# A change to a kernel

A Trainium2 kernel in raw Bass. Each change is traced through the code before it is run; then its result is given, and at the end why.

## The inputs

From the reference program:

~~~python
kernel_name = 'mk_macaron_d2_jaxref_r8_1d0d26'
~~~

The reference program's inputs, by name, type and shape:

~~~text
L0_attn_x: float32 [8, 512, 128]
L0_attn_W: float32 [256, 128]
L0_ffn_weight: float32 [128, 128]
L0_ffn_bias: float32 [128]
L1_attn_W_in: float32 [128, 512]
L1_attn_conv_w: float32 [256, 1, 4]
L1_attn_conv_b: float32 [256]
L1_attn_W_x: float32 [256, 96]
L1_attn_W_dt: float32 [64, 256]
L1_attn_b_dt: float32 [256]
L1_attn_A_log: float32 [256, 16]
L1_attn_D_param: float32 [256]
L1_attn_W_out: float32 [256, 128]
L1_ffn_Wq: float32 [16, 64, 128]
L1_ffn_Wk: float32 [16, 64, 128]
L1_ffn_Wv: float32 [8, 64, 128]
L1_ffn_Ws: float32 [16, 8, 128]
L1_ffn_Wd: float32 [16, 8, 128]
L1_ffn_Wo: float32 [8, 128, 64]
~~~

## The kernel

This version passes the check below. Parts that the changes do not touch are left out, as marked.

~~~python
from contextlib import ExitStack
import concourse.bass as bass
from concourse import mybir
F32 = mybir.dt.float32
F32R = mybir.dt.float32r
U32 = mybir.dt.uint32
ALU = mybir.AluOpType
ACT = mybir.ActivationFunctionType
X = mybir.AxisListType.X
P = 128
LN_EPS = 1e-5
NEG = -3.0e38
QBLOCK = 32
# ... lines 14 to 16 left out
def macaron_kernel(nc, x, L0_W, L0_w, L0_b, W_in, conv_w, conv_b, W_x, W_dt, b_dt, A_log, D_par,
                   W_out, Wq, Wk, Wv, Ws, Wd, Wo, out):
    B, S, D = x.shape
    J = S // P
    H, DH, _ = Wq.shape
    E = Wv.shape[0]
    DI = conv_w.shape[0]
    HALVES = DI // P
    NS = A_log.shape[1]
    RANK = W_dt.shape[0]
    XD = W_x.shape[1]
    CONV = conv_w.shape[2]
    NQ = D // QBLOCK
    JOBS = 2 * B + 3
    TV = P // E
    TO = P // H
# ... lines 33 to 35 left out
    with ctx:
        def sb(name, shape, dt=F32, at=ctx):
            return at.enter_context(nc.sbuf_tensor(name, shape, dt))
        sems = {}
        def sem(name):
            if name not in sems:
# ... lines 42 to 52 stand in the diff
        pv_d = nc.dram_tensor("pv_d", (S, E * DH), F32).ap()
        mix_d = nc.dram_tensor("mix_d", (S, E * H), F32).ap()
        mix_blocks = nc.dram_tensor("mix_blocks", (TV * (E * GV * TV * H + H),), F32).ap()
# ... lines 56 to 64 left out
        ident = sb("ident", [P, P])
        causal = sb("causal", [P, P])
        pow_half = sb("pow_half", [P, J])
        WkT = sb("WkT", [P, D])
        WvT = sb("WvT", [P, D])
        wdT = sb("wdT", [P, D])
        half_b = sb("half_b", [P, D])
        WqT = sb("WqT", [P, 2, H // 2, P], F32R)
        WkT_ = sb("WkT_", [P, 2, H // 2, P], F32R)
        Wve_split = sb("Wve_split", [P, 2, E * DH], F32R)
        gateT = sb("gateT", [P, 2, H * E])
        WoT = sb("WoT", [P, E // 2, D])
        first_key = sb("first_key", [P, E])
        w_in = sb("w_in", [P, 2 * DI])
        w_conv = sb("w_conv", [P, HALVES, CONV])
        b_conv = sb("b_conv", [P, HALVES])
        w_x = sb("w_x", [P, HALVES, XD])
        w_dt = sb("w_dt", [RANK, DI])
        b_dt_h = sb("b_dt_h", [P, HALVES])
        A_neg = sb("A_neg", [P, HALVES, NS])
        D_sb = sb("D_sb", [P, HALVES])
        w_out = sb("w_out", [P, HALVES, D])
        ln = {"stats": sb("stats", [P, J, 6]), "mv": sb("mv", [P, J, 2]), "var_e": sb("var_e", [P, J]),
              "rstd": sb("rstd", [P, J]), "nrm": sb("nrm", [P, J, D])}
        nrm = ln["nrm"]
        def links(eng, name):
            s, n = sem(name), [0]
            def link(ins):
                n[0] += 1
                ins.then_inc(s, 1)
            def linked():
                eng.wait_ge(s, n[0])
            return link, linked
        def layer_norm(dve, link, linked, xb, k, tag, bufs, part, done=None):
            stats, mv = bufs["stats"], bufs["mv"]
            linked()
            if part == 0:
                for j in range(J):
                    ins = dve.bn_stats(stats[:, j, :], xb[:, j, :])
                link(ins)
            elif part == 1:
                for j in range(J):
                    ins = dve.bn_aggr(mv[:, j, :], stats[:, j, :])
                link(ins)
                linked()
                dve.tensor_scalar(bufs["var_e"][:, :], mv[:, :, 1], LN_EPS, None, ALU.add).then_inc(sem(tag + "_var"), 1)
            else:
                dve.wait_ge(sem(tag + "_rstd"), k + 1)
                for j in range(J):
                    ins = dve.tensor_scalar(bufs["nrm"][:, j, :], xb[:, j, :], mv[:, j, 0:1], bufs["rstd"][:, j:j + 1],
                                            ALU.subtract, ALU.mult)
                if done is None:
                    link(ins)
                else:
                    ins.then_inc(done, 1)
# ... lines 120 to 123 left out
        QUANT_PARTS = 15
        def quantise_part(dve, link, linked, src, q, i, done):
            n = src.shape[1]
            z, p2, mg, t = q["z"][:, 0:n, :], q["p2"][:, 0:n, :], q["mg"][:, 0:n, :], q["t"][:, 0:n, :]
            sc, rs = q["sc"][:, 0:n], q["rs"][:, 0:n]
            def wide(a):
                return a.rearrange("p (n a) -> p n a", a=1).broadcast_to([P, n, QBLOCK])
            linked()
            if i == 0:
                link(dve.tensor_reduce(sc, src, X, ALU.max, apply_absolute_value=True))
            elif i == 1:
                link(dve.tensor_scalar(sc, sc, 1.0 / FP6_MAX, 1e-30, ALU.mult, ALU.max))
            elif i == 2:
                link(dve.reciprocal(rs, sc))
            elif i == 3:
                link(dve.tensor_tensor(z, src, wide(rs), ALU.mult))
            elif i == 4:
                link(dve.tensor_scalar(p2.bitcast(U32), z.bitcast(U32), 0x7F800000, None, ALU.bitwise_and))
            elif i == 5:
                link(dve.tensor_scalar(p2, p2, 1.0, 4.0, ALU.max, ALU.min))
            elif i == 6:
                link(dve.tensor_scalar(mg, p2, ROUND, None, ALU.mult))
            elif i == 7:
                link(dve.tensor_tensor(t, z, mg, ALU.add))
            elif i == 8:
                link(dve.tensor_tensor(t, t, mg, ALU.subtract))
            elif i == 9:
                link(dve.tensor_tensor(mg, t, z, ALU.subtract))
            elif i == 10:
                link(dve.scalar_tensor_tensor(out=mg, in0=mg, scalar=16.0, in1=p2, op0=ALU.mult, op1=ALU.is_ge))
            elif i == 11:
                link(dve.scalar_tensor_tensor(out=mg, in0=mg, scalar=0.125, in1=p2, op0=ALU.mult, op1=ALU.mult))
            elif i == 12:
                link(dve.tensor_tensor(t, t, mg, ALU.subtract))
            elif i == 13:
# ... lines 159 to 259 stand in the diff
        UNITS = H * J
        HALF = 2 * PAIRS
        NB, PROBT = 4, 8
        PW = 2 * DH
# ... lines 264 to 266 left out
        NJ = 2 * B
        ZEROINGS = P * (GV * TV * H + GO * TO * E) // (P * PROBT * S)
        JOB = [(0, 0), (0, 1), (0, 2), (0, 3), (0, 4), (1, 0), (0, 5), (1, 1), (0, 6), (1, 2), (0, 7), (1, 3), (1, 4),
# ... lines 270 to 286 stand in the diff
            "post": [(16 + 4 * c, "omix", c) for c in range(NCO)] + [(47, "out", 0)],
            "prep": [(11, "norm", 0), (15, "gate", 0), (16, "gate", 1)]
# ... lines 289 to 292 left out
            + [(46, "f_att", 0), (60, "f_z", 1), (62, "f_lin", 1)],
            "mamba": [(6, "m_norm", 0)] + [((7, 8, 9, 12)[c], "m_xz", c) for c in range(2 * HALVES)]
# ... lines 295 to 302 stand in the diff
            n_taken[what in BY_DVE] += 1
            full[what, c, n] = k + 1
            taken[what, c, n] = n_taken[what in BY_DVE]
            at_step.setdefault(g, []).append((k, what, c, n))
        LAST = slot(NJ) + 64
        NORM_AT, M_NORM_AT = (7, 8, 10), (2, 3, 5)
# ... lines 309 to 321 stand in the diff
        def by_act(v):
            return v % 2 == 1 or mamba_on(START + v)
# ... lines 324 to 331 left out
        def wait_taken(eng, what, c, n):
            eng.wait_ge(sem("extra_free_dve" if what in BY_DVE else "extra_free"), taken[what, c, n])
# ... lines 334 to 341 left out
        with ExitStack() as ph:
            def t(name, shape, dt=F32):
                return sb("h_" + name, shape, dt, at=ph)
# ... lines 345 to 383 left out
            TRI = J * (J + 1) // 2 * P
# ... lines 385 to 392 left out
            for o, (big, turned, rows_) in enumerate(((f_big, f_turned, f_rows), (ring, wide_b, wide_c))):
                fb = {"prob": packed(big[:, 0:TRI]), "probT": packed(big[:, TRI:2 * TRI]),
# ... lines 395 to 402 left out
            for name, shape in (("x", [P, 2, J, D]),
                                ("xpad", [P, HALVES, CONV - 1 + S]), ("b_rows", [P, 2, S]), ("c_rows", [P, 2, S]),
# ... lines 405 to 411 stand in the diff
                @block.sync
                def _(sp):
                    def v_load(i, p):
                        if p == 0:
                            for o in range(2):
                                sp.wait_ge(sem(f"v_out{o}"), 16 * NCV // 2 * (i + 1))
                        if PAIRS * i + p >= 2:
                            i_, p_ = divmod(PAIRS * i + p - 2, PAIRS)
                            wait_full(sp, "att", 2 * p_ + 1, i_)
# ... lines 421 to 456 left out
                        sp.wait_ge(sem("zeros"), 1)
# ... lines 458 to 506 left out
                    def c_load(b, n):
                        if NS * b + n >= 2:
# ... lines 509 to 514 stand in the diff
                            if kind == "heads":
# ... lines 516 to 522 stand in the diff
                            elif kind == "post":
                                kind_, b = JOB[n]
# ... lines 525 to 529 left out
                                if u == 14:
                                    if n >= 1:
                                        sp.wait_ge(sem("x_out"), 16 * n)
                                    sp.dma_start(x_post[:, :, :], rows(x_in[n])).then_inc(sem("x_post_in"), 16)
# ... lines 534 to 537 left out
                            elif kind == "mamba":
                                if u == 0:
# ... lines 540 to 542 left out
                                    sp.dma_start(mb["x"][:, n % 2, :, :], rows(x_res[n])).then_inc(sem("x_mamba_in"), 16)
# ... lines 544 to 555 left out
                                if u == AT["m_out", 0] + 3:
                                    wait_taken(sp, "m_out", 0, n)
# ... lines 558 to 578 stand in the diff
                                    if u == AT["value", j] + 2:
# ... lines 580 to 587 left out
                                if u == TOP_AT[1] + 2 * TOP_PARTS:
                                    sp.wait_ge(sem("chosen"), 2 * n + 2)
                                    sp.dma_start(rows(mo_d[n]), chosen[:, 1, :, :]).then_inc(sem("mo_out"), 16)
# ... lines 591 to 599 left out
                def _(pool):
                    def drive(b, v):
                        n, h = divmod(v, HALVES)
                        if n == 0:
                            pool.wait_ge(sem("dtx"), b + 1)
                        pool.wait_ge(sem(f"b_in{n % 2}"), 16 * (NS // 2 * b + n // 2 + 1))
                        wait_place_free(pool, b, v)
                        pool.tensor_tensor(mb["scan"][:, (b * UN + v) % NSC, :], mb["xpad"][:, h, CONV - 1:],
                                           mb["b_rows"][:, n % 2, :], ALU.mult).then_inc(sem("drive"), 1)
                    def add(b, v):
                        h = v % HALVES
                        if v > HALVES:
                            pool.wait_ge(sem("summed"), b * (UN - HALVES) + v - HALVES - 1)
# ... lines 613 to 623 stand in the diff
                                for k in range(3):
                                    if u == F_NORM_AT[k][1]:
                                        layer_norm_power(pool, f"f{o}_ln", fbs[o], 3 * m + k)
                            elif kind == "mamba":
                                if u == M_NORM_AT[1]:
                                    layer_norm_power(pool, "m_ln", mb, n)
                                for v in range(UN):
                                    if u == SCAN_AT[v] - 1:
                                        drive(n, v)
                                for v in range(HALVES, UN):
                                    if u == SCAN_AT[v] + 1:
                                        add(n, v)
                            elif kind == "prep":
                                if u == NORM_AT[1]:
                                    layer_norm_power(pool, "ln", ln, n)
                @block.tensor
                def _(pe):
# ... lines 641 to 661 left out
                        ins.then_inc(sem("turned"), 1)
# ... lines 663 to 675 left out
                    def piece(k, what, c, n):
                        if k >= 2:
                            wait_taken(pe, *order[k - 2][1:])
                        bank = ps[:, EB + k % 2, :]
                        if what.startswith("f_"):
                            f, m = front_set(n)
                            fb = fbs[f]
                        if what == "att":
                            ins = attend(bank, n, c)
                        elif what == "back":
                            wait_taken(pe, "att", 2 * c + 1, n)
                            for j in range(J):
                                ins = pe.transpose(bank[:, j * P:(j + 1) * P], attT[:, j * P:(j + 1) * P], ident[:, :])
# ... lines 689 to 694 stand in the diff
                            src = mb["nrm"] if what == "m_norm" else nrm
                            pe.wait_ge(sem("m_normed" if what == "m_norm" else "normed"), n + 1)
                            for j in range(J):
                                ins = pe.transpose(bank[:, j * P:(j + 1) * P], src[:, j, :], ident[:, :])
                        elif what == "gate":
                            wait_taken(pe, "norm", 0, n)
                            for j in (2 * c, 2 * c + 1):
                                ins = pe.matmul(bank[:, j % 2 * 2 * H * E:(j % 2 + 1) * 2 * H * E],
                                                nT[:, j * P:(j + 1) * P],
# ... lines 704 to 709 stand in the diff
                            pe.wait_ge(sem(f"pv2_in{c % 2}"), 16 * (NCV // 2 * n + c // 2 + 1))
                            for g in range(VG):
                                for o in range(2):
                                    at = (2 * g + o) * DH
# ... lines 714 to 722 left out
                        elif what == "out":
                            wait_taken(pe, "omix", NCO - 1, n)
                            for j in range(J):
                                for e in range(E // 2):
                                    ins = pe.matmul(bank[:, j * D:(j + 1) * D], aT[:, e, j * P:(j + 1) * P],
# ... lines 728 to 733 stand in the diff
                            for h in range(HALVES):
                                ins = pe.matmul(bank[0:XD, :], w_x[:, h, :], mb["conv"][:, h, :], start=(h == 0),
# ... lines 736 to 740 left out
                        elif what in ("f_z", "f_norm"):
                            if what == "f_z":
                                pe.wait_ge(sem(f"quantised{f}"), 2 * m + c + 1)
                                src = fb["z"].rearrange("p n b -> p (n b)")
# ... lines 745 to 773 left out
                        else:
                            assert what == "m_out"
                            pe.wait_ge(sem("y_gated"), n + 1)
                            for j in range(J):
                                for h in range(HALVES):
# ... lines 779 to 784 stand in the diff
                            turn_probs(v - 4)
                        if 0 <= v < NJ * UNITS and v % 2 == 0:
# ... lines 787 to 790 left out
                def _(act):
                    def softmax(v):
                        p, j, o = v // 8 % PAIRS, v % 8 // 2, v % 2
                        act.wait_ge(sem("row_max"), v // 2 + 1)
                        if v >= NB:
                            act.wait_ge(sem("turned"), v - NB + 1)
                        act.activation(prob[:, v % NB, :], ps[:, SB + v % 4, :], ACT.Exp, bias=nmax[:, p, j, o:o + 1],
                                       accum_out=den[:, p, j, o:o + 1]).then_inc(sem("prob"), 1)
                    def decay_of(b, v):
# ... lines 800 to 805 stand in the diff
                        act.activation(mb["decay"][:, w % NDC, :], mb["th"][:, h, :], ACT.Exp,
                                       scale=A_neg[:, h, n:n + 1]).then_inc(sem("decay"), 1)
                    def take(k, what, c, n):
                        act.wait_ge(sem("extra_full"), k + 1)
                        bank = ps[:, EB + k % 2, :]
                        if what.startswith("f_"):
                            f, m = front_set(n)
                            fb = fbs[f]
                        if what == "att":
                            if c % 2 == 0 and PAIRS * n + c // 2 >= 1:
                                n_, p_ = divmod(PAIRS * n + c // 2 - 1, PAIRS)
                                wait_full(act, "back", p_, n_)
# ... lines 818 to 823 stand in the diff
                        elif what == "norm":
# ... lines 825 to 858 left out
                        elif what == "m_xz" and c < HALVES:
                            if n >= 1:
                                act.wait_ge(sem("y_gated"), n)
# ... lines 862 to 868 stand in the diff
                            if n >= 1:
# ... lines 870 to 881 left out
                        else:
                            assert what in ("f_score", "f_turn")
# ... lines 884 to 889 stand in the diff
                            w = v - 5
                            act.wait_ge(sem("turned"), w + 1)
                            if w < PROBT:
                                act.wait_ge(sem("zeroed"), 16 * ZEROINGS)
                            if w >= PROBT:
                                n_, a_ = divmod(w // 4 - 2, HALF)
                                wait_full(act, "att", a_, n_)
# ... lines 897 to 921 left out
                def _(dve):
# ... lines 923 to 928 left out
                    def pair_done(i, p):
# ... lines 930 to 936 left out
                        dve.tensor_tensor(
# ... lines 938 to 940 left out
                            ALU.mult).then_inc(sem("extra_free_dve"), 1)
                    def take(k, what, c, n):
                        if what == "back":
                            pair_done(n, c)
# ... lines 945 to 951 stand in the diff
                            ins = dve.scalar_tensor_tensor(out=flat, in0=bank, scalar=0.5, in1=flat, op0=ALU.mult,
# ... lines 953 to 1089 left out
                    def read(b, v):
# ... lines 1091 to 1095 left out
                        dve.tensor_tensor(mb["y"][:, h, :] if n == 0 else place, place, mb["c_rows"][:, n % 2, :],
                                          ALU.mult).then_inc(sem("read"), 1)
                    def gate_y(n):
# ... lines 1099 to 1103 left out
                        link(ins)
                        dve.wait_ge(sem("z_silu"), n + 1)
# ... lines 1106 to 1111 stand in the diff
                            dve.wait_ge(sem("turned"), w + 1)
                            if w < PROBT:
                                dve.wait_ge(sem("zeroed"), 16 * ZEROINGS)
                            if w >= PROBT:
                                n_, a_ = divmod(w // 4 - 2, HALF)
                                wait_full(dve, "att", a_, n_)
                            dve.tensor_copy(probT[:, w % PROBT, :], ps[:, TB + w % 2, :]).then_inc(sem("probT_dve"), 1)
# ... lines 1119 to 1123 left out
                        for kind, n, u in live(g):
                            if kind == "prep":
# ... lines 1126 to 1136 stand in the diff
                                    if TOP_AT[a] <= u < TOP_AT[a] + 2 * TOP_PARTS - 1:
                                        top2(n, a, u - TOP_AT[a])
# ... lines 1139 to 1142 left out
                            elif kind == "mamba":
                                for v_ in range(UN):
                                    if u == SCAN_AT[v_] + 1:
                                        read(n, v_)
                                if u == M_NORM_AT[0]:
# ... lines 1148 to 1154 stand in the diff
                                    layer_norm(dve, link, linked, mb["x"][:, n % 2], n, "m_ln", mb, M_NORM_AT.index(u),
                                               done=sem("m_normed"))
                                if u == CONV_AT:
                                    dve.wait_ge(sem("pad"), 1)
# ... lines 1159 to 1173 left out
                                    dve.tensor_tensor(mb["xpad"][:, :, CONV - 1:], mb["th"], mb["conv"],
                                                      ALU.mult).then_inc(sem("dtx"), 1)
# ... lines 1176 to 1183 left out
def kernel(**inputs):
# ... lines 1185 to 1190 left out
    for name in _INS:
        a = _np.ascontiguousarray(inputs[name])
        arrays[f"in_{name}_dram"] = a
        args.append(nc.dram_tensor(f"in_{name}_dram", a.shape, _mybir.dt.from_np(a.dtype), kind="ExternalInput").ap())
    shape = inputs['L0_attn_x'].shape
    args.append(nc.dram_tensor("out_0_dram", shape, _mybir.dt.float32, kind="ExternalOutput").ap())
# ... lines 1197 to 1199 left out
~~~

## The check

Each version is built for the chip and then run in the instruction-level simulator with its race detector on. The run must end, and the outputs must be finite and agree with the reference within bounds. A version can fail by a data race, a semaphore race, a deadlock, NaN or inf, wrong values, a read of memory that it has not written, or a refusal by the build. The simulator fills memory that was never written with NaN and refuses most reads of bytes that still belong to an earlier tile. The race detector takes semaphore waits and drains, with what follows from them, as order. Queue order serves between TensorE's matmuls and transposes, except in the row-tile case below; on another engine it does not order a compute instruction's write after an earlier compute instruction's read, whatever the distance. It also counts as data races, when nothing orders them, two engines on one PSUM bank and 32-partition quadrant, reads included; two matmuls from different row tiles of one tiling mode into one bank and quadrant; and two Pool instructions in which different Q7 cores both read or both write the same 16 partitions, the cores being counted from each operand's start partition. A wait on an engine's compute instruction covers its earlier compute instructions. Most reads of SBUF or PSUM bytes last written under another tensor's name are refused, padding included.

## Change 1, to the kernel above

~~~diff
--- before.py
+++ after.py
@@ -42,11 +42,6 @@
                 sems[name] = ctx.enter_context(nc.semaphore(name))
             return sems[name]
         ps = ctx.enter_context(nc.psum_tensor("ps", [P, 8, 512], F32))
-        def zero_semaphores():
-            numbers = sorted(s.num for s in sems.values())
-            assert numbers == list(range(numbers[0], numbers[-1] + 1))
-            nc.gpsimd.sem_clear(range(numbers[0], numbers[-1] + 1))
-            nc.all_engine_barrier()
         v_d = nc.dram_tensor("v_d", (JOBS, S, H * DH), F32).ap()
         x_in = nc.dram_tensor("x_in", (JOBS, S, D), F32).ap()
         x_res = nc.dram_tensor("x_res", (B, S, D), F32).ap()
@@ -159,101 +154,6 @@
                 link(dve.tensor_scalar(t, t, -FP6_MAX, FP6_MAX, ALU.max, ALU.min))
             else:
                 dve.tensor_tensor(z, t, wide(sc), ALU.mult).then_inc(done, 1)
-        with ExitStack() as ph:
-            w_raw = {}
-            loads = [
-                ("L0_W", L0_W.rearrange("(a p) c -> p a c", p=P), [P, 2, D]),
-                ("L0_w", L0_w.rearrange("(a p) c -> p a c", p=P), [P, 1, D]),
-                ("Wq", Wq.rearrange("h d c -> (h d) c").rearrange("(a p) c -> p a c", p=P), [P, H * DH // P, D]),
-                ("Wk", Wk.rearrange("h d c -> (h d) c").rearrange("(a p) c -> p a c", p=P), [P, H * DH // P, D]),
-                ("Wv", Wv.rearrange("h d c -> (h d) c").rearrange("(a p) c -> p a c", p=P), [P, E * DH // P, D]),
-                ("Ws", Ws.rearrange("h d c -> (h d) c").rearrange("(a p) c -> p a c", p=P), [P, 1, D]),
-                ("Wd", Wd.rearrange("h d c -> (h d) c").rearrange("(a p) c -> p a c", p=P), [P, 1, D]),
-                ("Wo", Wo.rearrange("e f d -> f e d"), [P, E, DH]),
-            ]
-            for name, _, shape in loads:
-                w_raw[name] = sb("raw_" + name, shape, at=ph)
-            qk_f32 = sb("qk_f32", [P, 2, H // 2, P], at=ph)
-            WveT = sb("WveT", [P, E * DH], at=ph)
-            q0 = {k: sb("q0_" + k, [P, NQ, QBLOCK], at=ph) for k in ("z", "p2", "mg", "t")}
-            q0 |= {k: sb("q0_" + k, [P, NQ], at=ph) for k in ("sc", "rs")}
-            Wo_rows = w_raw["Wo"][:, :, :].rearrange("p (a b) d -> p a (b d)", b=2)
-            turns = [(w_raw["L0_W"][:, 0, :], WkT[:, :]), (w_raw["L0_W"][:, 1, :], WvT[:, :])]
-            turns += [(w_raw["Wv"][:, a, :], WveT[:, a * P:(a + 1) * P]) for a in range(E * DH // P)]
-            turns += [(w_raw["Ws"][:, 0, :], gateT[:, 0, :]), (w_raw["Wd"][:, 0, :], gateT[:, 1, :])]
-            turns += [(Wo_rows[:, a, :], WoT[:, a, :]) for a in range(E // 2)]
-            turns += [(w_raw["Wq"][:, a, :], qk_f32[:, 0, a, :]) for a in range(H // 2)]
-            turns += [(w_raw["Wk"][:, a, :], qk_f32[:, 1, a, :]) for a in range(H // 2)]
-            turns += [(q0["z"][:, :, :].rearrange("p n b -> p (n b)"), wdT[:, :])]
-            with nc.Block() as block:
-                @block.sync
-                def _(sp):
-                    for name, src, _ in loads:
-                        sp.dma_start(w_raw[name][:, :, :], src).then_inc(sem("weights"), 16)
-                    sp.dma_start(w_in[:, :], W_in).then_inc(sem("params"), 16)
-                    sp.dma_start(w_conv[:, :, :], conv_w.rearrange("(s p) a k -> p s (a k)", p=P)).then_inc(sem("params"), 16)
-                    sp.dma_start(w_x[:, :, :], W_x.rearrange("(s p) c -> p s c", p=P)).then_inc(sem("params"), 16)
-                    sp.dma_start(w_dt[:, :], W_dt).then_inc(sem("params"), 16)
-                    sp.dma_start(A_neg[:, :, :], A_log.rearrange("(s p) n -> p s n", p=P)).then_inc(sem("params"), 16)
-                    sp.dma_start(w_out[:, :, :], W_out.rearrange("(s p) c -> p s c", p=P)).then_inc(sem("params"), 16)
-                    with nc.allow_non_contiguous_dma(reason="per-channel vectors, a few hundred elements"):
-                        for dst, src in ((b_conv, conv_b), (b_dt_h, b_dt), (D_sb, D_par)):
-                            sp.dma_start(dst[:, :], src.rearrange("(s p) -> p s", p=P)).then_inc(sem("params"), 16)
-                    sp.dma_start(half_b[:, :], L0_b.rearrange("(a c) -> a c", a=1).broadcast_to([P, D])).then_inc(sem("params"), 16)
-                    sp.wait_ge(sem("params"), 16 * 10)
-                @block.gpsimd
-                def _(pool):
-                    pool.memset(ident[:, :], 0.0).then_inc(sem("fills"), 1)
-                    pool.memset(causal[:, :], 0.0).then_inc(sem("fills"), 1)
-                    pool.memset(pow_half[:, :], -0.5).then_inc(sem("fills"), 1)
-                    for e in range(E):
-                        pool.memset(first_key[:, e:e + 1], float(E - e)).then_inc(sem("fills"), 1)
-                    pool.wait_ge(sem("fills"), 3 + E)
-                    pool.affine_select(out=ident[:, :], in_=ident[:, :], compare_op=ALU.not_equal, fill=1.0,
-                                       base=0, pattern=[[-1, P]], channel_multiplier=1).then_inc(sem("ident"), 1)
-                    pool.affine_select(out=causal[:, :], in_=causal[:, :], compare_op=ALU.is_ge, fill=NEG,
-                                       base=0, pattern=[[-1, P]], channel_multiplier=1).then_inc(sem("masks"), 1)
-                @block.scalar
-                def _(act):
-                    act.wait_ge(sem("params"), 16 * 10)
-                    act.activation(A_neg[:, :, :], A_neg[:, :, :], ACT.Exp).then_inc(sem("A_exp"), 1)
-                    for n, (_, dst) in enumerate(turns):
-                        act.wait_ge(sem("turned"), n + 1)
-                        act.activation(dst, ps[:, n % 2, 0:D], ACT.Copy).then_inc(sem("turn_out"), 1)
-                    act.wait_ge(sem("turn_out"), len(turns))
-                    act.activation(Wve_split[:, 0, :], WveT[:, :], ACT.Copy).then_inc(sem("Wve_hi"), 1)
-                    act.activation(WqT[:, 0, :, :], qk_f32[:, 0, :, :], ACT.Copy,
-                                   scale=DH ** -0.5).then_inc(sem("Wqk_hi"), 1)
-                    act.activation(WkT_[:, 0, :, :], qk_f32[:, 1, :, :], ACT.Copy).then_inc(sem("Wqk_hi"), 1)
-                @block.tensor
-                def _(pe):
-                    pe.wait_ge(sem("weights"), 16 * len(loads))
-                    pe.wait_ge(sem("ident"), 1)
-                    for n, (src, _) in enumerate(turns):
-                        if n >= 2:
-                            pe.wait_ge(sem("turn_out"), n - 1)
-                        if n == len(turns) - 1:
-                            pe.wait_ge(sem("wq_ready"), 1)
-                        pe.transpose(ps[:, n % 2, 0:D], src, ident[:, :]).then_inc(sem("turned"), 1)
-                @block.vector
-                def _(dve):
-                    link, linked = links(dve, "dve_start")
-                    dve.wait_ge(sem("weights"), 16 * len(loads))
-                    for i in range(QUANT_PARTS):
-                        quantise_part(dve, link, linked, w_raw["L0_w"][:, :, :].rearrange("p a (n b) -> p (a n) b", b=QBLOCK),
-                                      q0, i, sem("wq_ready"))
-                    dve.wait_ge(sem("params"), 16 * 10)
-                    dve.tensor_scalar(half_b[:, :], half_b[:, :], 0.5, None, ALU.mult)
-                    dve.tensor_scalar(b_dt_h[:, :], b_dt_h[:, :], 0.5, None, ALU.mult)
-                    dve.wait_ge(sem("Wve_hi"), 1)
-                    dve.tensor_tensor(Wve_split[:, 1, :], WveT[:, :], Wve_split[:, 0, :].bitcast(F32), ALU.subtract)
-                    dve.wait_ge(sem("Wqk_hi"), 2)
-                    dve.scalar_tensor_tensor(out=WqT[:, 1, :, :], in0=qk_f32[:, 0, :, :], scalar=DH ** -0.5,
-                                             in1=WqT[:, 0, :, :].bitcast(F32), op0=ALU.mult, op1=ALU.subtract)
-                    dve.tensor_tensor(WkT_[:, 1, :, :], qk_f32[:, 1, :, :], WkT_[:, 0, :, :].bitcast(F32), ALU.subtract)
-                    dve.wait_ge(sem("A_exp"), 1)
-                    link(dve.tensor_scalar(A_neg[:, :, :], A_neg[:, :, :], -1.0, None, ALU.mult))
-            zero_semaphores()
         NCV, NCO = 8, 8
         VG, OG = GV // NCV, GO // NCO
         PAIRS = H // 2
@@ -270,17 +170,21 @@
                (1, 5), (1, 6), (1, 7)]
         JOB_OF = {what: i for i, what in enumerate(JOB)}
         assert len(JOB) == NJ
-        START = 128
+        FIRST_PREP = 57
+        START = FIRST_PREP + 50
         MAMBA_STEPS = 97
         def slot(i):
             return START + UNITS * i
-        BASE = {("heads", i): (slot(i), 1) for i in range(NJ)}
-        BASE |= {("prep", i): (slot(i - 1), 1) for i in range(NJ)}
-        BASE |= {("post", i): (slot(i + 1), 1) for i in range(NJ)}
-        BASE |= {("front", b): (4 * b, 1) for b in range(2)}
-        BASE |= {("front", b): (slot(b - 2), 1) for b in range(2, 5)}
-        BASE |= {("front", b): (slot(2 * b - 7), 2) for b in range(5, B)}
-        BASE |= {("mamba", b): (slot(1) + 54 + MAMBA_STEPS * b, 1) for b in range(B)}
+        BASE = {("heads", i): (slot(i), 2) for i in range(NJ)}
+        BASE |= {("prep", i): (slot(i - 1) if i else FIRST_PREP, 2) for i in range(NJ)}
+        BASE |= {("post", i): (slot(i + 1), 2) for i in range(NJ)}
+        BASE |= {("front", 0): (0, 2), ("front", 1): (40, 2), ("front", 2): (slot(0), 2), ("front", 3): (slot(0) + 24, 3),
+                 ("front", 4): (slot(1), 4)}
+        BASE |= {("front", b): (slot(2 * b - 7), 4) for b in range(5, B)}
+        BASE |= {("mamba", b): (slot(1) + 54 + MAMBA_STEPS * b, 2) for b in range(B)}
+        def step_of(kind, n, u):
+            base, pace = BASE[kind, n]
+            return base + (u * pace + 1) // 2
         PIECES = {
             "heads": [(4 * a + 10, "att", a) for a in range(HALF)] + [(8 * p + 17, "back", p) for p in range(PAIRS)]
             + [(8 * p - 5, "pq", p) for p in range(PAIRS)] + [(8 * p - 4, "pk", p) for p in range(PAIRS)],
@@ -295,8 +199,7 @@
             + [(14, "m_dbl", 0)] + [(17 + c, "m_dt", c) for c in range(HALVES)] + [(MAMBA_STEPS - 1, "m_out", 0)],
         }
         AT = {(what, c): u for pieces in PIECES.values() for u, what, c in pieces}
-        order = sorted((base + u * pace, what, c, n) for (kind, n), (base, pace) in BASE.items()
-                       for u, what, c in PIECES[kind])
+        order = sorted((step_of(kind, n, u), what, c, n) for kind, n in BASE for u, what, c in PIECES[kind])
         BY_DVE = {"back", "out", "f_lin", "f_att", "m_out"}
         full, taken, at_step, n_taken = {}, {}, {}, [0, 0]
         for k, (g, what, c, n) in enumerate(order):
@@ -309,13 +212,17 @@
         TOP_AT = (AT["gate", 1] + 2, 45)
         MIX_AT = TOP_AT[0] + 2 * TOP_PARTS
         MO_SPREAD_AT = 52
+        V_READY_AT = FIRST_PREP + AT["vmix", NCV - 1] + 3 - START
         CONV_AT, Z_AT, SILU_AT, DT_AT = 9, 14, 12, 20
         SCAN_AT = [23 + v * 70 // UN for v in range(UN)]
         F_NORM_AT = ((5, 6, 8), (22, 23, 25), (48, 49, 51))
         F_QUANT_AT = [[9 + i // 2 for i in range(QUANT_PARTS)], [52 + i // 2 for i in range(QUANT_PARTS)]]
+        live_at = {}
+        for kind, n in BASE:
+            for u in range(-8, 110):
+                live_at.setdefault(step_of(kind, n, u), []).append((kind, n, u))
         def live(g):
-            return [(kind, n, (g - base) // pace) for (kind, n), (base, pace) in BASE.items()
-                    if (g - base) % pace == 0 and -8 <= (g - base) // pace < 110]
+            return live_at.get(g, ())
         def mamba_on(g):
             return any(base + SCAN_AT[0] - 4 <= g < base + SCAN_AT[-1]
                        for (kind, _), (base, _) in BASE.items() if kind == "mamba")
@@ -405,7 +312,33 @@
                                 ("stats", [P, J, 6]), ("mv", [P, J, 2]), ("var_e", [P, J]), ("rstd", [P, J])):
                 mb[name] = t("m_" + name, shape)
             def front_set(n):
-                return (1, 0) if n == 1 else (0, max(0, n - 1))
+                return (1, n // 2) if n in (1, 3) else (0, (0, 0, 1, 0, 2, 3, 4, 5)[n])
+            w_raw = {"Wq": aT[:, 0:2, :].rearrange("p a (b c) -> p (a b) c", c=D),
+                     "Wk": aT[:, 2:4, :].rearrange("p a (b c) -> p (a b) c", c=D),
+                     "Wv": att2[:, 0, :, :].rearrange("p a (b c) -> p (a b c)", b=1).rearrange("p (a c) -> p a c", c=D),
+                     "Wo": att2[:, 1, :, :]}
+            small = mo_diag[:, :, :, :, :].rearrange("p a g t e -> p (a g t e)")
+            for k, (name, n) in enumerate((("L0_W", 2), ("L0_w", 1), ("Ws", 1), ("Wd", 1))):
+                at = (0, 2, 3, 4)[k] * D
+                w_raw[name] = small[:, at:at + n * D].rearrange("p (a c) -> p a c", c=D)
+            w_load = {"L0_W": L0_W.rearrange("(a p) c -> p a c", p=P), "L0_w": L0_w.rearrange("(a p) c -> p a c", p=P),
+                      "Wo": Wo.rearrange("e f d -> f e d")}
+            for name, w in (("Wq", Wq), ("Wk", Wk), ("Wv", Wv), ("Ws", Ws), ("Wd", Wd)):
+                w_load[name] = w.rearrange("h d c -> (h d) c").rearrange("(a p) c -> p a c", p=P)
+            qk_f32 = qk[:, :, :, :].rearrange("p a b s -> p a (b s)").rearrange("p a (n c) -> p a n c", c=P)
+            att_flat = att[:, :, :, :].rearrange("p a j c -> p (a j c)")
+            WveT = att_flat[:, 0:E * DH]
+            q0 = {name: att_flat[:, E * DH + k * D:E * DH + (k + 1) * D].rearrange("p (n b) -> p n b", b=QBLOCK)
+                  for k, name in enumerate(("z", "p2", "mg", "t"))}
+            q0 |= {name: t("q0_" + name, [P, NQ]) for name in ("sc", "rs")}
+            turns = [(w_raw["L0_W"][:, 0, :], WkT[:, :]), (w_raw["L0_W"][:, 1, :], WvT[:, :])]
+            turns += [(w_raw["Ws"][:, 0, :], gateT[:, 0, :]), (w_raw["Wd"][:, 0, :], gateT[:, 1, :])]
+            turns += [(w_raw["Wv"][:, a, :], WveT[:, a * P:(a + 1) * P]) for a in range(E * DH // P)]
+            turns += [(w_raw["Wo"][:, 2 * a:2 * a + 2, :].rearrange("p a c -> p (a c)"), WoT[:, a, :]) for a in range(E // 2)]
+            turns += [(q0["z"].rearrange("p n b -> p (n b)"), wdT[:, :])]
+            turns += [(w_raw["Wq"][:, a, :], qk_f32[:, 0, a, :]) for a in range(H // 2)]
+            turns += [(w_raw["Wk"][:, a, :], qk_f32[:, 1, a, :]) for a in range(H // 2)]
+            WD_TURN = 4 + E * DH // P + E // 2
             def rows(a):
                 return a.rearrange("(j p) c -> p j c", p=P)
             with nc.Block() as block:
@@ -509,6 +442,20 @@
                             sp.wait_ge(sem("read"), HALVES * (NS * b + n - 1))
                         sp.dma_start(mb["c_rows"][:, n % 2, :], dbl_d[NS + n:NS + n + 1, :].broadcast_to([P, S])
                                      ).then_inc(sem(f"c_in{n % 2}"), 16)
+                    sp.dma_start(fbs[0]["x"], rows(x[0])).then_inc(sem("x_front_in0"), 16)
+                    for name in ("L0_w", "L0_W"):
+                        sp.dma_start(w_raw[name], w_load[name]).then_inc(sem("w_front"), 16)
+                    sp.dma_start(half_b[:, :], L0_b.rearrange("(a c) -> a c", a=1).broadcast_to([P, D])).then_inc(sem("w_front"), 16)
+                    sp.dma_start(fbs[1]["x"], rows(x[1])).then_inc(sem("x_front_in1"), 16)
+                    sp.dma_start(A_neg[:, :, :], A_log.rearrange("(s p) n -> p s n", p=P)).then_inc(sem("A_in"), 16)
+                    sp.dma_start(w_in[:, :], W_in).then_inc(sem("params"), 16)
+                    sp.dma_start(w_conv[:, :, :], conv_w.rearrange("(s p) a k -> p s (a k)", p=P)).then_inc(sem("params"), 16)
+                    sp.dma_start(w_x[:, :, :], W_x.rearrange("(s p) c -> p s c", p=P)).then_inc(sem("params"), 16)
+                    sp.dma_start(w_dt[:, :], W_dt).then_inc(sem("params"), 16)
+                    sp.dma_start(w_out[:, :, :], W_out.rearrange("(s p) c -> p s c", p=P)).then_inc(sem("params"), 16)
+                    with nc.allow_non_contiguous_dma(reason="per-channel vectors, a few hundred elements"):
+                        for dst, src in ((b_conv, conv_b), (b_dt_h, b_dt), (D_sb, D_par)):
+                            sp.dma_start(dst[:, :], src.rearrange("(s p) -> p s", p=P)).then_inc(sem("params"), 16)
                     zero_blocks()
                     for g in range(LAST):
                         for kind, n, u in live(g):
@@ -516,7 +463,7 @@
                                 if u == MO_SPREAD_AT:
                                     mo_spread(n)
                                 for p in range(PAIRS):
-                                    if u == max(3, 8 * p):
+                                    if u == max(3 if n else V_READY_AT, 8 * p):
                                         v_load(n, p)
                                     if u == AT["back", p] + 2:
                                         att_store(n, p)
@@ -558,21 +505,22 @@
                                     sp.dma_start(rows(x_in[JOB_OF[1, n]]), mb["x"][:, n % 2, :, :]).then_inc(sem("x_mamba_out"), 16)
                             elif kind == "front":
                                 o, k = front_set(n)
-                                if u == 3:
-                                    if k >= 1:
-                                        sp.wait_ge(sem(f"x_front_out{o}"), 16 * k)
+                                if u == 3 and k >= 1:
+                                    sp.wait_ge(sem(f"x_front_out{o}"), 16 * k)
+                                    if n == 2:
+                                        sp.wait_ge(sem("normed"), 1)
                                     sp.dma_start(fbs[o]["x"], rows(x[n])).then_inc(sem(f"x_front_in{o}"), 16)
                                 if u == AT["f_lin", 1] + 2:
                                     wait_taken(sp, "f_lin", 1, n)
                                     sp.dma_start(rows(x_in[JOB_OF[0, n]]), fbs[o]["x"]).then_inc(sem(f"x_front_out{o}"), 16)
                             elif kind == "prep":
-                                if u == 5:
+                                if u == 5 and n >= 1:
                                     kind_, b = JOB[n]
                                     if kind_ == 0:
                                         sp.wait_ge(sem(f"x_front_out{front_set(b)[0]}"), 16 * (front_set(b)[1] + 1))
                                     else:
                                         sp.wait_ge(sem("x_mamba_out"), 16 * (b + 1))
-                                    if n >= 1:
+                                    if n >= 2:
                                         sp.wait_ge(sem("normed"), n)
                                     sp.dma_start(x_prep[:, :, :], rows(x_in[n])).then_inc(sem("x_prep_in"), 16)
                                 for j in range(J):
@@ -613,11 +561,23 @@
                         pool.wait_ge(sem("read"), b * UN + v + 1)
                         pool.tensor_tensor(mb["y"][:, h, :], mb["y"][:, h, :], mb["scan"][:, (b * UN + v) % NSC, :],
                                            ALU.add).then_inc(sem("summed"), 1)
-                    pool.memset(probT[:, :, :], 0.0).then_inc(sem("zeros"), 1)
-                    for h in range(HALVES):
-                        ins = pool.memset(mb["xpad"][:, h, 0:CONV - 1], 0.0)
-                    ins.then_inc(sem("pad"), 1)
+                    pool.memset(ident[:, :], 0.0).then_inc(sem("fills"), 1)
+                    pool.memset(pow_half[:, :], -0.5).then_inc(sem("fills"), 1)
+                    pool.wait_ge(sem("fills"), 2)
+                    pool.affine_select(out=ident[:, :], in_=ident[:, :], compare_op=ALU.not_equal, fill=1.0,
+                                       base=0, pattern=[[-1, P]], channel_multiplier=1).then_inc(sem("ident"), 1)
                     for g in range(LAST):
+                        if g == 9:
+                            pool.memset(probT[:, :, :], 0.0).then_inc(sem("zeros"), 1)
+                            pool.memset(causal[:, :], 0.0).then_inc(sem("fills"), 1)
+                            pool.wait_ge(sem("fills"), 3)
+                            pool.affine_select(out=causal[:, :], in_=causal[:, :], compare_op=ALU.is_ge, fill=NEG,
+                                               base=0, pattern=[[-1, P]], channel_multiplier=1).then_inc(sem("masks"), 1)
+                            for e in range(E):
+                                pool.memset(first_key[:, e:e + 1], float(E - e)).then_inc(sem("masks"), 1)
+                            for h in range(HALVES):
+                                ins = pool.memset(mb["xpad"][:, h, 0:CONV - 1], 0.0)
+                            ins.then_inc(sem("pad"), 1)
                         for kind, n, u in live(g):
                             if kind == "front":
                                 o, m = front_set(n)
@@ -689,6 +649,7 @@
                         elif what in ("pq", "pk"):
                             if c == 0:
                                 pe.wait_ge(sem("nT_split"), n + 1)
+                                pe.wait_ge(sem("w_split"), 3)
                             w_split = WqT if what == "pq" else WkT_
                             ins = three_passes(bank, lambda i: w_split[:, i, c, :], nT_split[:, n % 2])
                         elif what in ("norm", "m_norm"):
@@ -704,6 +665,7 @@
                                                 gateT[:, :, :].rearrange("p a c -> p (a c)"), start=True, stop=True)
                         elif what == "value":
                             pe.wait_ge(sem("nT_split"), n + 1)
+                            pe.wait_ge(sem("w_split"), 3)
                             ins = three_passes(bank, lambda i: nT_split[:, n % 2, i, c * P:(c + 1) * P], Wve_split)
                         elif what == "vmix":
                             pe.wait_ge(sem(f"mix_diag_in{c % 2}"), 16 * (NCV // 2 * n + c // 2 + 1))
@@ -728,6 +690,7 @@
                                                     WoT[:, e, :], start=(e == 0), stop=(e == E // 2 - 1))
                         elif what == "m_xz":
                             wait_taken(pe, "m_norm", 0, n)
+                            pe.wait_ge(sem("params"), 16 * 8)
                             ins = pe.matmul(bank, w_in[:, c * P:(c + 1) * P], mb["nT"][:, :], start=True, stop=True)
                         elif what == "m_dbl":
                             pe.wait_ge(sem("conv_silu"), n + 1)
@@ -779,6 +742,19 @@
                                     ins = pe.matmul(bank[:, j * D:(j + 1) * D], mb["y"][:, h, j * P:(j + 1) * P],
                                                     w_out[:, h, :], start=(h == 0), stop=(h == HALVES - 1))
                         ins.then_inc(sem("extra_full"), 1)
+                    pe.wait_ge(sem("ident"), 1)
+                    pe.wait_ge(sem("w_front"), 16 * 3)
+                    for n, (src, _) in enumerate(turns):
+                        if n == 2:
+                            pe.wait_ge(sem("weights"), 16 * 4)
+                        if n == WD_TURN:
+                            pe.wait_ge(sem("wq_ready"), 1)
+                        if n == WD_TURN + 1:
+                            pe.wait_ge(sem("weights_qk"), 16 * 2)
+                        if n >= 2:
+                            pe.wait_ge(sem("w_turned_out"), n - 1)
+                        pe.transpose(ps[:, n % 2, 0:D], src, ident[:, :]).then_inc(sem("w_turned"), 1)
+                    pe.wait_ge(sem("w_turned_out"), len(turns))
                     for g in range(LAST):
                         v = g - START
                         if 0 <= v - 4 < NJ * UNITS:
@@ -800,6 +776,7 @@
                         n, h = divmod(v, HALVES)
                         if v == 0:
                             act.wait_ge(sem("dt"), b + 1)
+                            act.wait_ge(sem("A_neg"), 1)
                         w = b * UN + v
                         if w >= NDC:
                             act.wait_ge(sem("state"), w - NDC + 1)
@@ -818,6 +795,8 @@
                             ins = act.activation(attT[:, c % 2 * 2 * P:(c % 2 + 1) * 2 * P], bank[:, 0:2 * P], ACT.Copy)
                         elif what in ("pq", "pk"):
                             w = 4 * (PAIRS * n + c - 1)
+                            if n == 0 and c < 2:
+                                act.wait_ge(sem("w_split"), 3)
                             if w >= 4:
                                 act.wait_ge(sem("score"), w)
                             ins = act.activation(qk[:, c % 2, 0 if what == "pq" else 1, :], bank, ACT.Copy)
@@ -862,7 +841,7 @@
                             ins = act.activation(mb["xpad"][:, c, CONV - 1:], bank, ACT.Copy)
                         elif what == "m_xz":
                             if n == 0:
-                                act.wait_ge(sem("x_front_out1"), 16)
+                                act.wait_ge(sem("x_front_out1"), 16 * 2)
                             act.activation(mb["zs"][:, c - HALVES, :], bank, ACT.Copy)
                             ins = act.activation(mb["y"][:, c - HALVES, :], bank, ACT.Tanh, scale=0.5)
                         elif what == "m_dbl":
@@ -884,6 +863,19 @@
                             w = (c + 1) * P
                             ins = act.activation(fb["prob" if what == "f_score" else "probT"][c], bank[:, 0:w], ACT.Copy)
                         ins.then_inc(sem("extra_free"), 1)
+                    for name in ("Ws", "Wd", "Wv", "Wo", "Wq", "Wk"):
+                        act.dma_start(w_raw[name], w_load[name]
+                                      ).then_inc(sem("weights_qk" if name in ("Wq", "Wk") else "weights"), 16)
+                    for n, (_, dst) in enumerate(turns):
+                        act.wait_ge(sem("w_turned"), n + 1)
+                        act.activation(dst, ps[:, n % 2, 0:D], ACT.Copy).then_inc(sem("w_turned_out"), 1)
+                    act.wait_ge(sem("w_turned_out"), len(turns))
+                    act.activation(Wve_split[:, 0, :], WveT, ACT.Copy).then_inc(sem("Wve_hi"), 1)
+                    act.activation(WqT[:, 0, :, :], qk_f32[:, 0, :, :], ACT.Copy,
+                                   scale=DH ** -0.5).then_inc(sem("Wqk_hi"), 1)
+                    act.activation(WkT_[:, 0, :, :], qk_f32[:, 1, :, :], ACT.Copy).then_inc(sem("Wqk_hi"), 1)
+                    act.wait_ge(sem("A_in"), 16)
+                    act.activation(A_neg[:, :, :], A_neg[:, :, :], ACT.Exp).then_inc(sem("A_exp"), 1)
                     for g in range(LAST):
                         v = g - START
                         if 0 <= v - 5 < NJ * UNITS and by_act(v - 5):
@@ -945,7 +937,7 @@
                             return
                         bank = ps[:, EB + k % 2, :]
                         dve.wait_ge(sem("extra_full"), k + 1)
-                        fb = fbs[front_set(n)[0]]
+                        fb = fbs[front_set(n)[0]] if what.startswith("f_") else None
                         if what == "f_lin":
                             flat = fb["x"].rearrange("p j c -> p (j c)")
                             linked()
@@ -1106,6 +1098,31 @@
                         linked()
                         dve.tensor_tensor(mb["y"], mb["y"], mb["zs"], ALU.mult).then_inc(sem("y_gated"), 1)
                     for g in range(LAST):
+                        if g == 5:
+                            dve.wait_ge(sem("w_front"), 16 * 3)
+                        if 5 <= g < 8:
+                            for i in range(5 * (g - 5), 5 * (g - 4)):
+                                quantise_part(dve, link, linked, w_raw["L0_w"].rearrange("p a (n b) -> p (a n) b", b=QBLOCK),
+                                              q0, i, sem("wq_ready"))
+                        if g == 17:
+                            link(dve.tensor_scalar(half_b[:, :], half_b[:, :], 0.5, None, ALU.mult))
+                            linked()
+                        if g == 19:
+                            dve.wait_ge(sem("Wve_hi"), 1)
+                            dve.tensor_tensor(Wve_split[:, 1, :], WveT, Wve_split[:, 0, :].bitcast(F32),
+                                              ALU.subtract).then_inc(sem("w_split"), 1)
+                            dve.wait_ge(sem("Wqk_hi"), 2)
+                            dve.scalar_tensor_tensor(out=WqT[:, 1, :, :], in0=qk_f32[:, 0, :, :], scalar=DH ** -0.5,
+                                                     in1=WqT[:, 0, :, :].bitcast(F32), op0=ALU.mult,
+                                                     op1=ALU.subtract).then_inc(sem("w_split"), 1)
+                            dve.tensor_tensor(WkT_[:, 1, :, :], qk_f32[:, 1, :, :], WkT_[:, 0, :, :].bitcast(F32),
+                                              ALU.subtract).then_inc(sem("w_split"), 1)
+                        if g == 29:
+                            dve.wait_ge(sem("A_exp"), 1)
+                            dve.tensor_scalar(A_neg[:, :, :], A_neg[:, :, :], -1.0, None, ALU.mult).then_inc(sem("A_neg"), 1)
+                            dve.wait_ge(sem("params"), 16 * 8)
+                            link(dve.tensor_scalar(b_dt_h[:, :], b_dt_h[:, :], 0.5, None, ALU.mult))
+                            dve.wait_ge(sem("masks"), 1 + E)
                         v = g - START
                         if 0 <= v - 5 < NJ * UNITS and not by_act(v - 5):
                             w = v - 5
@@ -1126,11 +1143,14 @@
                                 if u == AT["norm", 0] + 2:
                                     split_nT(n)
                                 if u == NORM_AT[0]:
-                                    dve.wait_ge(sem("x_prep_in"), 16 * (n + 1))
+                                    if n == 0:
+                                        wait_taken(dve, "f_lin", 1, 0)
+                                    else:
+                                        dve.wait_ge(sem("x_prep_in"), 16 * n)
                                 if u == NORM_AT[2] and n >= 1:
                                     wait_full(dve, "norm", 0, n - 1)
                                 if u in NORM_AT:
-                                    layer_norm(dve, link, linked, x_prep, n, "ln", ln, NORM_AT.index(u), done=sem("normed"))
+                                    layer_norm(dve, link, linked, x_prep if n else fbs[0]["x"], n, "ln", ln, NORM_AT.index(u), done=sem("normed"))
                                 if u == TOP_AT[0]:
                                     wait_taken(dve, "gate", 1, n)
                                 for a in range(2):
@@ -1148,7 +1168,7 @@
                                     dve.wait_ge(sem("x_mamba_in"), 16 * (n + 1))
                                 if u == M_NORM_AT[2]:
                                     if n == 0:
-                                        dve.wait_ge(sem("x_front_out1"), 16)
+                                        dve.wait_ge(sem("x_front_out1"), 16 * 2)
                                     else:
                                         wait_full(dve, "m_out", 0, n - 1)
                                 if u in M_NORM_AT:
~~~

### Trace

**Step 1. Hunks in order.**
- `zero_semaphores` goes, and so does the whole start block with its raw weights, turns and splits.
- `START = FIRST_PREP + 50` is 107. Pace now counts half steps through `step_of`. Fronts move, with front 3 at `slot(0) + 24`, pace 3. `order` and `live` follow.
- `V_READY_AT` and `live_at` are added.
- `front_set` puts 1 and 3 in set 1. Staging aliases go onto `aT`, `att2`, `mo_diag`, `qk` and `att`. `turns` is reordered.
- sp: preloads on `w_front`, `A_in` and `params`. Job 0's `v_load` moves. Front and prep loads are guarded anew.
- Pool: ident and pow_half come first, the rest at g == 9.
- PE: new waits on `w_split` and `params`, and the turns before its loop.
- ACT: weight DMAs, turn copies, hi halves, new waits.
- DVE: quantise at g 5 to 7, half_b at 17, lo halves at 19, A_neg at 29. Prep 0 reads `fbs[0]["x"]`.

**Step 2. Sizes.** `JOB` names b 0 to 7, so B = 8 and NJ = 16. `softmax` uses `v % 8 // 2` for j, so J = 4. Wq fits `aT[:, 0:2, :]`: with S = 512 and D = 128 that is 1024 columns, eight blocks of D. So H // 2 = 8, H = 16 and UNITS = 64. Slots stand at 107, 171, 235, 299.

**Step 3. Do semaphores start right without the clear?** The old phases shared `turned` and cleared it. The new turns use `w_turned` and `w_turned_out`, so the main loop's `turned` begins at zero. Other waits: `w_front` takes L0_w, L0_W and half_b, which is 48. `params` takes five matrices and three vectors, which is 128 = `16 * 8`. `weights` takes Ws, Wd, Wv and Wo, 64; `weights_qk` takes 32. `masks` takes one select and E memsets, matching `1 + E`. Each of these shared DMA semaphores is waited on only at its full total, so partial increments from the sixteen engines cannot mislead.

**Step 4. The turns.** n = 0, 1 read L0_W, and n = 2, 3 read Ws and Wd after `weights`. Wv and Wo follow. The quantised block sits at 4 + E*DH//P + E//2, which is `WD_TURN`; Wq comes next, behind `weights_qk`. Banks alternate 0 and 1. Turn 2 waits `w_turned_out >= 1`, so bank 0 has been copied out. At the end PE waits for `len(turns)` before any piece. No bank is shared while being read.

**Step 5. Can the start lock up?** PE waits for `wq_ready` from DVE's g 5 to 7. Front 0's norm parts are at 5, 6 and 8, needing x_front_in0 and Pool's power at step 6, neither dependent on PE. sp blocks on `zeros` until Pool's g = 9, but its loads were issued before that wait. ACT waits for turns, then `A_in`, issued before too. DVE's g = 19 wait for `Wve_hi` comes after it has given `wq_ready`. The cycle does not close.

**Step 6. Who overwrites staged bytes?** `qk_f32` lies in both slots of `qk`. ACT's first writes there, n = 0 with c = 0 and 1, wait `w_split >= 3`, which DVE increments after its last read. Later c reuse those slots in ACT's order with that wait passed. `WveT` and `q0` lie in `att`. The `att` copies follow `extra_full` from a PE that has already waited `w_split` 3 in `pq`. `L0_w` in `mo_diag` is read by DVE before `wq_ready`, and PE waits on that. `aT` and `att2` get real data only in job 0's post, after slot(1), behind PE work. The `mo_diag` load itself is left out.

**Step 7. Splits and constants.** `pq`, `pk` and `value` wait `w_split` 3. Its DVE increments follow `Wve_hi` and `Wqk_hi` 2, so both halves exist. `decay_of` waits `A_neg`. `b_dt_h` is scaled with only a `link`, but mamba's `m_normed` is a later DVE instruction and a wait on it covers the earlier one. `m_xz` waits `params` for `w_in`, so later PE reads of `w_x` and `w_out` are covered.

**Step 8. Fronts on set 0.** Front 0 runs 0 to 64. Prep 0 reads `fbs[0]["x"]` at 57 + 7 = 64 after `wait_taken(dve, "f_lin", 1, 0)`. Is that DVE's own later instruction? The piece is at step 62; the take loop is in left-out lines. sp awaits the same take at step 64, which suggests step 63 but does not prove it. Front 2 reloads that x at step 110, after `x_front_out0` 16 and `normed` 1, so prep 0's reads are finished. Front 4 runs 171 to 299; its prep is at 299 + 5. Front 5 loads at 305. These hold.

**Step 9. Front 3 against mamba 0.** `f_lin` 1 is at 131 + (186 + 1)//2 = 224 and its store at 131 + 96 = 227. Mamba 0 begins at 171 + 54 = 225, two steps earlier. Does it write set 1's memory early? `mb["x"]`, `stats` and `mv` are named as own tensors. The shared writes begin at M_NORM_AT[2], step 230, behind `x_front_out1` 32, and ACT's z copy waits 32 as well. sp issues that store at 227, DVE's take is in step order earlier, so no lock. Front 3's own load waits `x_front_out1` 16, after front 1 is stored.

**Step 10. Counts for prep.** n = 0 loads nothing; DVE waits `16 * n` for n >= 1. Load 2 waits `normed` 2, which covers prep 1. sp's dropped wait for x_in[0] returns at front 2's step 110, before post 0's load at 171 + 14. For b = 3, `front_set` gives (1, 1), so the prep wait is 32, matched by front 3's store.

**Step 11. Prep 0 is only 50 steps ahead.** PE's first `att` is at 117 and needs `v_load`, which needs every `v_out`. So the last `vmix` must stand before 117, that is at u < 60; its list is left out. `V_READY_AT` moves the load to three steps past the last vmix, so sp does not wait for a store it has yet to issue, if stores go at +2. Prep 1 starts at 107 over prep 0's tail: its gate at 122, its chooser at 125. Guards on `pv_d` and the gate buffer are left out. This remains the open place.

**Step 12. Legality.** The aliases are plain fp32 views as far as printed, of equal column counts; 640 columns of `mo_diag` are needed. New SBUF is only `q0_sc` and `q0_rs`. In DVE's `take`, `front_set` is now called only for `f_` pieces, so n up to 15 does not overrun the tuple.

**Step 13. Weighing.** No printed line gives a fault. The riskiest new access is ACT's write of `qk` over the staged Wq and Wk, closed by `act.wait_ge(sem("w_split"), 3)`. What stays possible is a deadlock at the first `att` from the shorter lead, or a race in the prep overlap. A pass is the forecast.

Verdict before the run: it passes the check (chance of passing: 70 in 100).

### Result

The version passed the check. It also gave the right result on a Trainium2 chip.

## Why change 1 passed

A near version failed with a semaphore race:

~~~text
SemaphoreRace: PE (I-4854) waits for semaphore $162 weights >= 80, which can be met by Activation (I-22210) (incremented it to 16), Activation (I-22211) (incremented it to 32), Activation (I-22212) (incremented it to 48), Activation (I-22213) (incremented it to 64), Activation (I-22214) (incremented it to 80) and also by Activation (I-22211) (incremented it to 32), Activation (I-22212) (incremented it to 48), Activation (I-22213) (incremented it to 64), Activation (I-22214) (incremented it to 80), Activation (I-22215) (incremented it to 96): on hardware the wait may pass after either.
~~~

From that version to this one:

~~~diff
--- before.py
+++ after.py
@@ -747,7 +747,9 @@
                     for n, (src, _) in enumerate(turns):
                         if n == 2:
-                            pe.wait_ge(sem("weights"), 16 * 5)
+                            pe.wait_ge(sem("weights"), 16 * 4)
                         if n == WD_TURN:
                             pe.wait_ge(sem("wq_ready"), 1)
+                        if n == WD_TURN + 1:
+                            pe.wait_ge(sem("weights_qk"), 16 * 2)
                         if n >= 2:
                             pe.wait_ge(sem("w_turned_out"), n - 1)
@@ -863,5 +865,6 @@
                         ins.then_inc(sem("extra_free"), 1)
                     for name in ("Ws", "Wd", "Wv", "Wo", "Wq", "Wk"):
-                        act.dma_start(w_raw[name], w_load[name]).then_inc(sem("weights"), 16)
+                        act.dma_start(w_raw[name], w_load[name]
+                                      ).then_inc(sem("weights_qk" if name in ("Wq", "Wk") else "weights"), 16)
                     for n, (_, dst) in enumerate(turns):
                         act.wait_ge(sem("w_turned"), n + 1)
~~~

The place that could most easily have broken is the weight loads that ACT now issues in one loop while PE starts on part of them. The near version put all six DMAs on `weights` and let PE wait for `16 * 5`, so that the last one, Wk, could still be in flight. Its message says that `weights >= 80` can be met by the increments of I-22210 to I-22214, and also by those of I-22211 to I-22215: any five of the six transfers make 80, so the wait does not show that the first five have landed.

The Trainium skill's DMA page gives the rule: DMAs issued from one engine need not complete in issue order, and a total shared by transfers in flight can fill from a later one.

In the passing version `sem("weights_qk" if name in ("Wq", "Wk") else "weights")` leaves four transfers on `weights`. PE waits for `16 * 4` before turn 2, and for `16 * 2` on `weights_qk` at `n == WD_TURN + 1`, before the first Wq turn. Each wait asks for its semaphore's full total, so only one set of increments can meet it.

The trace in hindsight. The forecast was right. Step 3 decided it: four transfers give 64 on `weights`, two give 32 on `weights_qk`, and each wait takes the full total. Step 4 places the waits before the turns that need them.

Step 9 holds in "two steps earlier": the mamba start at 225 is two steps before the store at 227, and `f_lin` 1 is itself at 131 + 93 = 224, so the mamba start follows the piece and precedes only the store.

Steps 8 and 11 rested on left-out lines, step 6 in part on the unseen `mo_diag` load. The pass settles their doubts about a lock at the first `att` and a race in the prep overlap, as far as the simulator shows; the chip run gave the right result.

To carry over. When loads that were awaited together are split so that work starts after some of them, check that every increment a wait does not count is ordered after that wait or after the increments it counts, or that the wait asks for the full total of its semaphore; a partial total over several DMAs in flight does not tell which have landed.
